# A change to a kernel

A Trainium2 kernel in raw Bass. Each change is traced through the code before it is run; then its result is given, and at the end why.

## The inputs

From the reference program:

~~~python
kernel_name = 'mk_audio_tower_d1_tok_aud1d512_r4_f5ffe8'
~~~

The reference program's inputs, by name, type and shape:

~~~text
x: float32 [64, 4000]
L0_attn_W_in: float32 [644, 128]
L0_attn_conv_w: float32 [384, 1, 4]
L0_attn_conv_b: float32 [384]
L0_attn_dt_bias: float32 [4]
L0_attn_A_log: float32 [4]
L0_attn_D: float32 [4]
L0_attn_norm_w: float32 [256]
L0_attn_W_out: float32 [128, 256]
L0_ffn_gate_w: float32 [128, 16]
L0_ffn_w1: float32 [16, 128, 512]
L0_ffn_b1: float32 [16, 512]
L0_ffn_w2: float32 [16, 512, 128]
L0_ffn_b2: float32 [16, 128]
L0_ffn_sw1: float32 [128, 512]
L0_ffn_sb1: float32 [512]
L0_ffn_sw2: float32 [512, 128]
L0_ffn_sb2: float32 [128]
~~~

## The kernel

This version passes the check below. Parts that the changes do not touch are left out, as marked.

~~~python
from contextlib import ExitStack
import numpy as np
import concourse.bass as bass
from concourse import mybir
F32 = mybir.dt.float32
F16 = mybir.dt.float16
BF16 = mybir.dt.bfloat16
I32 = mybir.dt.int32
U32 = mybir.dt.uint32
ALU = mybir.AluOpType
ACT = mybir.ActivationFunctionType
AX = mybir.AxisListType
B, S = 64, 33
HOP = 128
NBLK = S + 1
TOK = 3 * S
T = -(-B // 3)
PAIRS = T // 2
BANKS = -(-T // 4)
PAIR = 2 * TOK
NTOK = B * S
D, DIN, NST, NH, HD = 128, 256, 64, 4, 64
E, HID, HC = 16, 512, 4
CAP = NTOK // E
EPS = 1e-5
MAIN = 128
LEFT = CAP - MAIN
NL = E * LEFT
SLOTB = 16
SLOTA = -(-CAP // SLOTB)
ROW = D + E
GROUPS = 3
BIG = 4096.0
VALUE0 = T * TOK // 2
XCUT = ((0, 2), (2, 6), (6, 12), (12, 17), (17, 22))
AHEAD = 12
NORM1 = ((0, 8), (8, 16), (16, T))
NORM2 = ((0, 14), (14, 20), (20, T))
DIGITS = 15
WORK = 7500
QUARTER = E // 4
SEGC = 15
SEGS = -(-T * NH // SEGC)
def program(nc, a):
    ctx = ExitStack()
    with ctx:
        def sb(name, shape, dt=F32):
            return ctx.enter_context(nc.sbuf_tensor(name, shape, dt))
        def sem(name):
            return ctx.enter_context(nc.semaphore(name))
        xT = sb("xT", [128, 2, T * TOK])
        wtok = sb("wtok", [128, 2 * D])
        w_in = sb("w_in", [128, 644])
        w_out_raw = sb("w_out_raw", [128, 2, D])
        w_out = sb("w_out", [128, 2, D])
# ... lines 56 to 61 left out
        later, upto = seg[:, 0:TOK], seg[:, TOK:TOK + S]
        ident = sb("ident", [128, 128])
        ones = sb("ones", [128, TOK])
        gate_w = sb("gate_w", [128, E])
# ... lines 66 to 74 left out
        def const(n):
            nonlocal at
            at += n
            return consts[:, at - n:at]
# ... lines 79 to 100 left out
        half_neg = sb("half_neg", [TOK, T])
        share = sb("share", [128, 1])
        eps2 = sb("eps2", [TOK, 2])
        dtw = sb("dtw", [TOK, 6, T * NH])
        dt_x, dt_abs, dt_exp, dt_log, dt, decay = (dtw[:, n, :] for n in range(6))
        rms = sb("rms", [TOK, 2, T])
        exp_a = sb("exp_a", [TOK, NH])
        work = sb("work", [128, WORK])
        used = [0]
        def carve(p, *shape):
            n = int(np.prod(shape))
            used[0] += n
            assert used[0] <= WORK
            ap = work[0:p, used[0] - n:used[0]]
            names = "abcd"[:len(shape)]
            if len(shape) == 1:
                return ap
            return ap.rearrange(f"p ({' '.join(names)}) -> p {' '.join(names)}", **dict(zip(names[1:], shape[1:])))
        taps3 = carve(128, 3, PAIR)
        tap1 = carve(128, 3, PAIR)
        conv = carve(128, 3, PAIR)
        xs2 = carve(128, 2, 2, PAIR)
        bs = carve(NST, 2, PAIR)
        cs = carve(NST, 2, PAIR)
        zs = carve(128, 2, PAIR)
        xrow = carve(TOK, 2, DIN)
        g_tri = carve(TOK, 2, TOK)
        gm = carve(TOK, 2, NH, TOK)
        ysk = carve(128, 2, PAIR)
        yg = carve(128, 2, 2, PAIR)
        ysq2 = carve(128, 2, PAIR)
        ysq = carve(128, PAIR)
        ysq_last = carve(128, 2, PAIR)
        samples = xT[:, :, :].rearrange("p k n -> p (k n)")
        decays = samples[0:TOK, 0:T * NH * S].rearrange("p (t n) -> p t n", n=S)
        spread = table[:, :, :].rearrange("p t c -> p (t c)")[:, 0:T * NH * S].rearrange("p (t n) -> p t n", n=S)
        used[0] = 0
        got = carve(128, E + 2, ROW)
        ys = carve(128, 4, D)
        yl = carve(NL, 2, D)
        hid = carve(128, 2, HC, PAIR)
        stage = carve(TOK, 2, 2, D)
        xe = xT[:, 0, 0:E * CAP].rearrange("p (e c) -> p e c", e=E)
        ye = uT[:, 0:E * CAP].rearrange("p (e c) -> p e c", e=E)
        mx = sb("mx", [TOK, T])
        den = sb("den", [TOK, T])
        rden = sb("rden", [TOK, T])
        ex = sb("ex", [TOK, T, E])
        prob = sb("prob", [TOK, 8 * GROUPS, E])
        pse = sb("pse", [128, GROUPS, TOK])
        hits = xT[:, 1, 0:2 * GROUPS * TOK].bitcast(F16)[:, 0:3 * GROUPS * TOK]\
            .rearrange("p (k g n) -> p k g n", k=3, g=GROUPS)
        cnt = sb("cnt", [128, 3], F16)
        met = sb("met", [128, 3])
        digit_i = sb("digit_i", [128, DIGITS + 1, 4], I32)
        cand = sb("cand", [128, 4], I32)
        settled = sb("settled", [128, 4], I32)
        digit = sb("digit", [128, 1])
        digit_bits = sb("digit_bits", [128, 1], I32)
        same16 = sb("same16", [128, 128], F16)
        m6 = sb("m6", [128, 2, GROUPS, TOK])
        ge = sb("ge", [128, GROUPS, TOK])
        rank = sb("rank", [128, 2, GROUPS, TOK])
        tot = sb("tot", [128, 6])
        pre = sb("pre", [128, 6])
        off = sb("off", [128, 6])
        pos = sb("pos", [128, GROUPS, TOK])
        pos_i = sb("pos_i", [TOK, E, T], I32)
        pa_i = sb("pa_i", [TOK, E, T], I32)
        pb_i = sb("pb_i", [TOK, E, T], I32)
        pa_h = sb("pa_h", [TOK, E, T], F16)
        pb_h = sb("pb_h", [TOK, E, T], F16)
        iota_t = sb("iota_t", [TOK, SLOTB, T], F16)
        value16 = sb("value16", [TOK, T], F16)
        slide16 = sb("slide16", [128, SLOTB + MAIN], F16)
        sel16 = sb("sel16", [128, NL], F16)
        hotV = o[:, :, :].rearrange("p t c -> p (t c)")[:, 0:T * E * SLOTA // 2].bitcast(F16)\
            .rearrange("p (e n t) -> p e n t", e=E, n=SLOTA)
        hotA = xT[0:TOK, 1, 0:T * E * SLOTA // 2].bitcast(F16).rearrange("p (e n t) -> p e n t", e=E, n=SLOTA)
        hotB = u[:, :, :].rearrange("p t c -> p (t c)").bitcast(F16).rearrange("p (e n t) -> p e n t", e=E, n=SLOTB)
        dg = sb("dg", [QUARTER * SLOTA, 4, QUARTER, SLOTB], F16)
        dgl = sb("dgl", [QUARTER * SLOTA, NL], F16)
        idx = sb("idx", [128, E], U32)
        idx_l = sb("idx_l", [NL, 2], U32)
        idx_lf = sb("idx_lf", [NL, 1])
        idx_rowf = sb("idx_rowf", [NL, NL])
        eqm = sb("eqm", [NL, NL])
        eqe = sb("eqe", [NL, NL])
        dup = sb("dup", [NL, 4])
        idx_s = sb("idx_s", [NL, 1], U32)
        sc_l = sb("sc_l", [NL, E + 1])
        yel = sb("yel", [128, NL])
        ps = ctx.enter_context(nc.psum_tensor("ps", [128, 8, 512], F32))
        psf = ps[:, :, :].rearrange("p b n -> p (b n)")
        x_ld = {c: sem(f"x_ld{c}") for c, _ in XCUT}
        ld = {n: sem("ld_" + n) for n in (
            "wtok", "w_in", "cols", "rows", "tri", "seg", "ident", "w_out", "gate", "sw1", "sw2",
            "sb2", "biases", "w1", "w2", "consts")}
        h_mm, h_sb, st_a = sem("h_mm"), sem("h_sb"), sem("st_a")
        var_ok, pow_ok, u_ok, uT_mm, uT_sb = sem("var_ok"), sem("pow_ok"), sem("u_ok"), sem("uT_mm"), sem("uT_sb")
        dt_mm, dtx_ok, log_ok, dec_ok, spread_ok, seg_mm, seg_ok, lm_ok = (sem(n) for n in (
            "dt_mm", "dtx_ok", "log_ok", "dec_ok", "spread_ok", "seg_mm", "seg_ok", "lm_ok"))
        v_step, a_step, p_step = sem("v_step"), sem("a_step"), sem("p_step")
        ua_ok, u2a_ok, shift_ok = sem("ua_ok"), sem("u2a_ok"), sem("shift_ok")
        prep_v, prep_p, exp_a_ok = sem("prep_v"), sem("prep_p"), sem("exp_a_ok")
        x_mm, bc_mm, z_mm, y_mm, xtr_mm, g_mm, o_mm = (sem(n) for n in (
            "x_mm", "bc_mm", "z_mm", "y_mm", "xtr_mm", "g_mm", "o_mm"))
        taps, gtri_ok, sk_ok, sq_ok, xrow_ok, o_sb = (sem(n) for n in (
            "taps", "gtri_ok", "sk_ok", "sq_ok", "xrow_ok", "o_sb"))
        bc_ok, yg_ok, xs_ok, zs_ok, gm_ok, ysq_ok = (sem(n) for n in (
            "bc_ok", "yg_ok", "xs_ok", "zs_ok", "gm_ok", "ysq_ok"))
        conv_ok, tap1_zero, ysq_last_ok = sem("conv_ok"), sem("tap1_zero"), sem("ysq_last_ok")
        tap_v, tap0_ok, ms_ok, rms_ok = (sem(n) for n in ("tap_v", "tap0_ok", "ms_ok", "rms_ok"))
        h2_ok, st2_ok, u2_ok, u2T_mm, u2T_sb, hb_ok = (sem(n) for n in (
            "h2_ok", "st2_ok", "u2_ok", "u2T_mm", "u2T_sb", "hb_ok"))
        lg_mm, sm_v, sm_a, prob_ok, pT_mm, pT_sb, tab_st = (sem(n) for n in (
            "lg_mm", "sm_v", "sm_a", "prob_ok", "pT_mm", "pT_sb", "tab_st"))
        cmp_ok, cnt_mm, srch_v, l1_mm, hid_ok, l2_mm, stg_ok = (sem(n) for n in (
            "cmp_ok", "cnt_mm", "srch_v", "l1_mm", "hid_ok", "l2_mm", "stg_ok"))
        out_st = [sem("out_st0"), sem("out_st1")]
        tot_ok, off_mm, pos_ok, posT_mm, hot_ok, lst_mm = (sem(n) for n in (
            "tot_ok", "off_mm", "pos_ok", "posT_mm", "hot_ok", "lst_mm"))
        zero_ok, odd_st = sem("zero_ok"), sem("odd_st")
        added, joined = [sem("added0"), sem("added1")], sem("joined")
        hot_a = sem("hot_a")
        dg_ok, idx_mm, idx_ok, dgl_ok = sem("dg_ok"), sem("idx_mm"), sem("idx_ok"), sem("dgl_ok")
        left_idx_ok = sem("left_idx_ok")
        got_ld = [sem(f"got_ld{n}") for n in range(E + 2)]
        xe_mm, xe_sb, e1_mm, e1_ok, e2_mm, ye_ok, yt_mm, ys_ok = (sem(n) for n in (
            "xe_mm", "xe_sb", "e1_mm", "e1_ok", "e2_mm", "ye_ok", "yt_mm", "ys_ok"))
        yel_ok, left_ok, left_mm, dup_ok = sem("yel_ok"), sem("left_ok"), sem("left_mm"), sem("dup_ok")
        table_dram = nc.dram_tensor("table_dram", (T * TOK, ROW), F32).ap()
        out = a["out"]
        odd_dram = nc.dram_tensor("odd_dram", (NTOK, D), F32).ap()
        block = ctx.enter_context(nc.Block())
        def tile_of(ap, t, n=1):
            return ap[:, bass.ds(t * TOK, n * TOK)]
        def by_seq(ap):
            return ap.rearrange("p (s k) -> p s k", k=S)
        def pair(i):
            return not isinstance(i, int) or 0 <= i < PAIRS
        def steady(eng, block_):
            with eng.Fori(0, (PAIRS - 4) // 2) as r:
                for q in range(2):
                    block_(2 * r + (3 + q), (3 + q) % 2)
            for i in range(3 + 2 * ((PAIRS - 4) // 2), PAIRS + 2):
                block_(i, i % 2)
        def seg_part(c):
            return slice(c * SEGC, min((c + 1) * SEGC, T * NH))
        def seg_bank(c):
            return ps[0:TOK, (4, 7, 5)[c % 3], 0:S * (min((c + 1) * SEGC, T * NH) - c * SEGC)]
        def first_pair(i):
            return isinstance(i, int) and i == 0
        def last(i):
            return isinstance(i, int) and i == PAIRS - 1
        def ps_h(t, n=1):
            return psf[0:TOK, bass.ds(t * 128, n * 128)]
        XA, XB, BC = ps[:, 0, 0:PAIR], ps[:, 0, PAIR:2 * PAIR], ps[:, 1, 0:PAIR]
        Z = ps[:, 2, 0:2 * PAIR]
        G = ps[0:TOK, 3, 0:2 * TOK].rearrange("p (j k) -> p j k", j=2)
        Y = ps[:, 5, 0:2 * PAIR].rearrange("p (c n) -> p c n", c=2)
        XR = ps[0:TOK, 6, :].rearrange("p (j c) -> p j c", j=2)
        O = ps[0:TOK, 7, 0:2 * (D + 1)].rearrange("p (j c) -> p j c", j=2)
        @block.sync
        def _(sp):
            for dst, name, key in (
                    (wtok[:, :], "wtok", "wtok"), *((xT[:, :, c * TOK:n * TOK], c, n) for c, n in XCUT), (w_in[:, :], "w_in", "w_in"),
                    (ident[:, :], "ident", "ident"), (rows[:, :], "rows", "rows"), (tri[:, :], "tri", "tri"),
                    (seg[:, :], "seg", "seg"), (cols[:, :], "cols", "cols"),
                    (w_out_raw[:, :, :], "w_out", "w_out"), (gate_w[:, :], "gate_w", "gate"),
                    (consts[:, :], "consts", "consts"), (sw1[:, :], "sw1", "sw1"), (sw2[:, :, :], "sw2", "sw2"),
                    (sb2[:, :], "sb2", "sb2"), (biases[:, :], "biases", "biases"),
                    (w1[:, :, :], "w1", "w1"), (w2[:, :, :], "w2", "w2")):
                if isinstance(name, int):
                    sp.dma_start(dst, a["xT"][:, :, name * TOK:key * TOK]).then_inc(x_ld[name], 16)
                    continue
                sp.dma_start(dst, a[name]).then_inc(ld[key], 16)
            sp.wait_ge(zero_ok, 1)
            sp.dma_start(odd_dram.rearrange("(p r) c -> p r c", r=B // 2),
                         zero[0:NTOK // (B // 2), :].unsqueeze(1).broadcast_to([NTOK // (B // 2), B // 2, D])).then_inc(odd_st, 16)
            sp.wait_ge(prob_ok, 2)
            sp.dma_start(table_dram.rearrange("(t p) c -> p t c", p=TOK), table[:, :, :]).then_inc(tab_st, 16)
            with sp.Fori(0, PAIRS // 2) as i:
                for q in range(2):
                    sp.wait_ge(stg_ok, 2 * i + q + 1)
                    sp.dma_start(out[bass.ds((2 * i + q) * PAIR, PAIR), :].rearrange("(j p) c -> p j c", p=TOK),
                                 stage[:, q, :, :]).then_inc(out_st[q], 16)
            sp.wait_ge(stg_ok, PAIRS)
            sp.dma_start(out[(PAIRS - 1) * PAIR:NTOK - S, :], stage[:, 0, 0, :]).then_inc(out_st[0], 16)
            sp.dma_start(out[NTOK - S:NTOK, :], stage[0:S, 0, 1, :]).then_inc(out_st[0], 16)
        @block.tensor
        def _(pe):
            def project(p):
                if pair(p) and pair(p - 1):
                    pe.wait_ge(taps, 3 * p)
                if pair(p):
                    pe.matmul(BC, w_in[:, 512:640], tile_of(uT, 2 * p, 2), start=True, stop=True).then_inc(bc_mm, 1)
                    for dst, c in ((XA, 256), (XB, 384)):
                        mm = pe.matmul(dst, w_in[:, c:c + 128], tile_of(uT, 2 * p, 2), start=True, stop=True)
                    mm.then_inc(x_mm, 1)
            def block_mm(i, q):
                if pair(i):
                    if pair(i - 1):
                        pe.wait_ge(gtri_ok, i)
                    pe.wait_ge(bc_ok, i + 1)
                    for j in range(2):
                        mm = pe.matmul(G[:, j, :], bs[:, q, j * TOK:(j + 1) * TOK], cs[:, q, j * TOK:(j + 1) * TOK],
                                       start=True, stop=True)
                    mm.then_inc(g_mm, 1)
                project(i + 2)
                if pair(i):
                    pe.wait_ge(xs_ok, i + 1)
                    for j in range(2):
                        for c in range(2):
                            mm = pe.transpose(XR[:, j, c * 128:(c + 1) * 128], xs2[:, q, c, j * TOK:(j + 1) * TOK],
                                              ident[:, :])
                    mm.then_inc(xtr_mm, 1)
                    if pair(i - 1):
                        pe.wait_ge(zs_ok, i)
                    for c in range(2):
                        mm = pe.matmul(Z[:, c * PAIR:(c + 1) * PAIR], w_in[:, c * 128:(c + 1) * 128],
                                       tile_of(uT, 2 * i, 2), start=True, stop=True)
                    mm.then_inc(z_mm, 1)
                if pair(i - 2):
                    pe.wait_ge(yg_ok, i - 1)
                    if last(i - 2):
                        pe.wait_ge(ysq_last_ok, 1)
                    else:
                        pe.wait_ge(ysq_ok, i - 1)
                    if pair(i - 3):
                        pe.wait_ge(o_sb, i - 2)
                    for j in range(2):
                        for c in range(2):
                            pe.matmul(O[:, j, 0:D], yg[:, q, c, j * TOK:(j + 1) * TOK], w_out[:, c, :],
                                      start=(c == 0), stop=(c == 1))
                        if last(i - 2):
                            for c in range(2):
                                mm = pe.matmul(O[:, j, D:D + 1], ysq_last[:, c, j * TOK:(j + 1) * TOK], share[:, :],
                                               start=(c == 0), stop=(c == 1))
                        else:
                            mm = pe.matmul(O[:, j, D:D + 1], ysq[:, j * TOK:(j + 1) * TOK], share[:, :],
                                           start=True, stop=True)
                    mm.then_inc(o_mm, 1)
                if pair(i):
                    pe.wait_ge(gm_ok, i + 1)
                    pe.wait_ge(xrow_ok, i + 1)
                    if pair(i - 1):
                        pe.wait_ge(sk_ok, i)
                    for j in range(2):
                        for hh in range(NH):
                            mm = pe.matmul(Y[64 * (hh % 2):64 * (hh % 2) + 64, hh // 2, j * TOK:(j + 1) * TOK],
                                           xrow[:, j, hh * HD:(hh + 1) * HD], gm[:, j, hh, :], start=True, stop=True)
                    mm.then_inc(y_mm, 1)
            pe.wait_ge(ld["wtok"], 16)
            for t in range(T):
                if t in x_ld:
                    pe.wait_ge(x_ld[t], 16)
                for half in range(2):
                    mm = pe.matmul(ps_h(t), xT[:, half, t * TOK:(t + 1) * TOK], wtok[:, half * D:(half + 1) * D],
                                   start=(half == 0), stop=(half == 1))
                mm.then_inc(h_mm, 1)
            pe.wait_ge(ld["ident"], 16)
            def turn_tiles(t0, t1, src, even, odd, turned, alone=0):
                for t in range(t0, t1):
                    if t < alone:
                        pe.wait_ge(even, t + 1)
                    elif t % 2:
                        pe.wait_ge(odd, (t - alone) // 2 + 1)
                    else:
                        pe.wait_ge(even, alone + (t - alone) // 2 + 1)
                    pe.transpose(psf[:, t * 128:t * 128 + TOK], src[:, t, 0:D], ident[0:TOK, 0:TOK]).then_inc(turned, 1)
            for k, (t0, t1) in enumerate(NORM1):
                pe.wait_ge(h_sb, -(-t1 // 4))
                turn_tiles(t0, t1, u, u_ok, ua_ok, uT_mm)
                if k == 0:
                    pe.wait_ge(ld["w_in"], 16)
                    pe.wait_ge(uT_sb, 2)
                    project(0)
                for t in range(t0, t1):
                    pe.wait_ge(uT_sb, t // 4 + 1)
                    mm = pe.matmul(ps[0:TOK, 6, t * NH:(t + 1) * NH], tile_of(uT, t), w_in[:, 640:644],
                                   start=True, stop=True)
            mm.then_inc(dt_mm, 1)
            project(1)
            pe.wait_ge(dtx_ok, 1)
            pe.wait_ge(ld["seg"], 16)
            for c in range(SEGS):
                pe.wait_ge(spread_ok, c + 1)
                if c >= 3:
                    pe.wait_ge(seg_ok, c - 2)
                pe.matmul(seg_bank(c), later, spread[:, seg_part(c), :].rearrange("p t n -> p (t n)"),
                          start=True, stop=True).then_inc(seg_mm, 1)
            pe.wait_ge(prep_v, 1)
            for i in range(3):
                block_mm(i, i % 2)
            steady(pe, block_mm)
            def l1(p):
                for c in range(HC):
                    mm = pe.matmul(ps[:, 2 * (p % 2) + c // 2, (c % 2) * PAIR:(c % 2 + 1) * PAIR],
                                   sw1[:, c * 128:(c + 1) * 128], tile_of(uT, 2 * p, 2), start=True, stop=True)
                mm.then_inc(l1_mm, 1)
            def l2(p):
                pe.wait_ge(hid_ok, p + 1)
                if p >= 2:
                    pe.wait_ge(stg_ok, p - 1)
                for j in range(2):
                    for c in range(HC):
                        mm = pe.matmul(ps[0:TOK, 4 + p % 2, j * D:(j + 1) * D], hid[:, p % 2, c, j * TOK:(j + 1) * TOK],
                                       sw2[:, c, :], start=(c == 0), stop=(c == HC - 1))
                mm.then_inc(l2_mm, 1)
            pe.wait_ge(ld["gate"], 16)
            pe.wait_ge(zs_ok, PAIRS)
            pe.wait_ge(yg_ok, PAIRS)
            turn_tiles(*NORM2[0], table, u2_ok, u2a_ok, u2T_mm, NORM2[0][1])
            for t in range(T):
                if t == 8:
                    turn_tiles(*NORM2[1], table, u2_ok, u2a_ok, u2T_mm, NORM2[0][1])
                if t == 14:
                    turn_tiles(*NORM2[2], table, u2_ok, u2a_ok, u2T_mm, NORM2[0][1])
                pe.wait_ge(u2T_sb, t // 4 + 1)
                mm = pe.matmul(ps[0:TOK, 6, t * E:(t + 1) * E], tile_of(uT, t), gate_w[:, :], start=True, stop=True)
            mm.then_inc(lg_mm, 1)
            pe.wait_ge(ld["sw1"], 16)
            l1(0)
            pe.wait_ge(prob_ok, 1)
            for g in range(GROUPS):
                mm = pe.transpose(ps[:, 7, g * TOK:(g + 1) * TOK],
                                  prob[:, 8 * g:8 * g + 8, :].rearrange("p t e -> p (t e)"), ident[0:TOK, 0:TOK])
            mm.then_inc(pT_mm, 1)
            l1(1)
            pe.wait_ge(ld["sw2"], 16)
            pe.wait_ge(prep_p, 9)
            pe.wait_ge(pT_sb, 1)
            for m in range(DIGITS):
                pe.wait_ge(cmp_ok, m + 1)
                pe.matmul(ps[:, 7, 0:3], same16[:, :], cnt[:, :], start=True, stop=True).then_inc(cnt_mm, 1)
                if m % 2:
                    l1(m // 2 + 2)
                else:
                    l2(m // 2)
            l1(9)
            pe.wait_ge(tot_ok, 1)
            pe.matmul(ps[:, 7, 0:6], same_e, pre[:, :], start=True, stop=False)
            pe.matmul(ps[:, 7, 0:6], below, tot[:, :], start=False, stop=True).then_inc(off_mm, 1)
            l2(8)
            pe.wait_ge(pos_ok, 1)
            for g in range(GROUPS):
                mm = pe.transpose(ps[0:TOK, 6, g * 128:(g + 1) * 128], pos[:, g, :], ident[:, :])
            mm.then_inc(posT_mm, 1)
            l1(10)
            l2(9)
            def lists(k, t0, t1):
                es = slice(QUARTER * k, QUARTER * (k + 1))
                for t in range(t0, t1):
                    mm = pe.matmul(ps[0:QUARTER * SLOTA, 6 + k % 2, 0:QUARTER * SLOTB],
                                   hotV[:, es, :, t].rearrange("p e n -> p (e n)"),
                                   hotB[:, es, :, t].rearrange("p e n -> p (e n)"), start=(t == 0), stop=(t == T - 1))
                return mm
            def index_column(k):
                pe.wait_ge(dg_ok, k + 1)
                if k == 2:
                    pe.wait_ge(idx_ok, 1)
                if k == 3:
                    pe.wait_ge(left_idx_ok, 1)
                for b in range(SLOTB):
                    mm = pe.matmul(ps[:, 2 + k % 2, 0:QUARTER], slide16[0:QUARTER * SLOTA, SLOTB - b:SLOTB - b + MAIN],
                                   dg[:, k, :, b], start=(b == 0), stop=(b == SLOTB - 1))
                mm.then_inc(idx_mm, 1)
            def left_column(n):
                pe.wait_ge(dgl_ok, n)
                if n > 1:
                    pe.wait_ge(idx_ok, 3)
                rows_ = dgl[:, 0:n * NL // 2]
                mm = pe.matmul(ps[0:n * NL // 2, 4 - n, 16:17], rows_, sel16[0:QUARTER * SLOTA, 0:1], start=True, stop=True)
                if n > 1:
                    mm = pe.matmul(ps[0:NL, 4 - n, 32:32 + NL], sel16[0:QUARTER * SLOTA, :], rows_, start=True, stop=True)
                mm.then_inc(idx_mm, 1)
            for k in range(4):
                pe.wait_ge(hot_ok, k + 1)
                if k == 3:
                    left_column(1)
                if k:
                    lists(k, 0, T // 2)
                    index_column(k - 1)
                    mm = lists(k, T // 2, T)
                else:
                    mm = lists(k, 0, T)
                mm.then_inc(lst_mm, 1)
            index_column(3)
            left_column(2)
            l2(10)
            pe.wait_ge(ld["w1"], 16)
            pe.wait_ge(ld["w2"], 16)
            def first_left(n):
                pe.wait_ge(got_ld[E + n], 16)
                item = n * (E // 2 + 1)
                if n:
                    pe.wait_ge(xe_sb, item - 1)
                m = NL // 2 * (n + 1)
                pe.transpose(ps[:, 7 - item % 2, 0:m], got[0:m, E + n, 0:D], ident[0:m, 0:m]).then_inc(xe_mm, 1)
            def first(e):
                item = e + 1 + e // (E // 2)
                pe.wait_ge(got_ld[e], 16)
                if item >= 2:
                    pe.wait_ge(xe_sb, item - 1)
                pe.transpose(ps[:, 7 - item % 2, 128:256], got[:, e, 0:D], ident[:, :]).then_inc(xe_mm, 1)
            def layer1(e):
                pe.wait_ge(xe_sb, e + 2 + e // (E // 2))
                if e >= 2:
                    pe.wait_ge(e1_ok, e - 1)
                elif e:
                    pe.wait_ge(dup_ok, 1)
                b = 2 * (e % 2)
                for c in range(HC):
                    mm = pe.matmul(ps[:, b + c // 2, (c % 2) * CAP:(c % 2 + 1) * CAP], w1[:, e, c * 128:(c + 1) * 128],
                                   xe[:, e, :], start=True, stop=True)
                mm.then_inc(e1_mm, 1)
            def layer2(e):
                pe.wait_ge(e1_ok, e + 1)
                if e >= 2:
                    pe.wait_ge(ys_ok, e - 1)
                for c in range(HC):
                    mm = pe.matmul(ps[:, 4 + e % 2, 0:CAP], w2[:, e, c * D:(c + 1) * D], hid[:, e % 2, c, 0:CAP],
                                   start=(c == 0), stop=(c == HC - 1))
                mm.then_inc(e2_mm, 1)
            def turn(e):
                pe.wait_ge(ye_ok, e + 1)
                if e >= 2:
                    pe.wait_ge(ys_ok, e - 1)
                pe.transpose(ps[:, 4 + e % 2, 256:384], ye[:, e, 0:MAIN], ident[:, :]).then_inc(yt_mm, 1)
            first_left(0)
            first(0)
            for e in range(E):
                if e + 1 == E // 2:
                    first_left(1)
                if e + 1 < E:
                    first(e + 1)
                layer1(e)
                if e:
                    layer2(e - 1)
                if e >= 2:
                    turn(e - 2)
            layer2(E - 1)
            turn(E - 2)
            turn(E - 1)
            pe.wait_ge(yel_ok, 1)
            pe.transpose(ps[0:NL, 6, 0:D], yel[:, :], ident[:, :]).then_inc(yt_mm, 1)
            pe.wait_ge(left_ok, 1)
            pe.matmul(ps[0:NL, 6, 256:256 + D], eqm[:, :], yl[:, 0, :], start=True, stop=True).then_inc(left_mm, 1)
        @block.scalar
        def _(act):
# ... lines 552 to 564 left out
            def swish_bc(p, q):
                if pair(p):
                    act.wait_ge(conv_ok, 2 * p + 1)
                    if pair(p - 2):
                        act.wait_ge(g_mm, p - 1)
                    act.activation(bs[:, q, :], conv[0:NST, 2, :], ACT.Silu)
                    act.activation(cs[:, q, :], conv[NST:2 * NST, 2, :], ACT.Silu).then_inc(bc_ok, 1)
            def swish_x(p, q):
                if pair(p):
                    act.wait_ge(conv_ok, 2 * p + 2)
                    if pair(p - 2):
                        act.wait_ge(sk_ok, p - 1)
                        act.wait_ge(xtr_mm, p - 1)
                    act.activation(xs2[:, q, :, :], conv[:, 0:2, :], ACT.Silu).then_inc(xs_ok, 1)
            def block_act(i, q):
# ... lines 580 to 587 left out
                if pair(i):
# ... lines 589 to 591 left out
                    act.activation(zs[:, :, :].rearrange("p c n -> p (c n)"), Z, ACT.Silu).then_inc(zs_ok, 1)
                if pair(i - 1) and not last(i - 1):
                    act.wait_ge(yg_ok, i)
                    if pair(i - 2):
# ... lines 596 to 602 left out
            def keep_h(g):
                n = min(4, T - 4 * g)
                act.wait_ge(h_mm, 4 * g + n)
                act.activation(h[:, 4 * g:4 * g + n, :].rearrange("p t c -> p (t c)"), ps_h(4 * g, n), ACT.Copy)\
                   .then_inc(h_sb, 1)
            def normalise(t0, t1, src, dst, ok):
                for t in range(t0 + 1, t1, 2):
                    act.activation(dst[:, t, 0:D], src[:, t, :], ACT.Identity, scale=rstd[:, t:t + 1],
                                   bias=shift[:, t:t + 1]).then_inc(ok, 1)
            def keep_turned(g, turned, kept):
                n = min(4, T - 4 * g)
                act.wait_ge(turned, 4 * g + n)
                act.activation(tile_of(uT, 4 * g, n).rearrange("p (t c) -> p t c", t=n),
                               psf[:, g * 512:g * 512 + n * 128].rearrange("p (t c) -> p t c", t=n)[:, :, 0:TOK],
                               ACT.Copy).then_inc(kept, 1)
# ... lines 618 to 638 left out
            act.wait_ge(a_step, 1)
            act.activation(zs[:, 0, 0:1], ident[:, 0:1], ACT.Ln, bias=1.0).then_inc(a_step, 1)
            act.activation(exp_a[:, :], a_log, ACT.Exp).then_inc(exp_a_ok, 1)
            act.wait_ge(dtx_ok, 1)
# ... lines 643 to 664 left out
            def gelu(p, q):
                act.wait_ge(l1_mm, p + 1)
                for c in range(HC):
                    g_ = act.activation(hid[:, q, c, :], ps[:, 2 * q + c // 2, (c % 2) * PAIR:(c % 2 + 1) * PAIR],
                                        ACT.Gelu_apprx_tanh, bias=sb1[:, c:c + 1])
                g_.then_inc(hid_ok, 1)
            act.activation(hid[:, 0, 0, 0:1], ident[:, 0:1], ACT.Gelu_apprx_tanh).then_inc(a_step, 1)
            act.wait_ge(a_step, 5)
            with act.Fori(0, PAIRS // 2) as i:
# ... lines 674 to 694 left out
        def _(pool):
# ... lines 696 to 703 left out
            def root(k, t0, t1):
                pool.wait_ge(var_ok, k)
                pool.tensor_tensor(rstd[:, t0:t1], s_var[:, t0:t1], half_neg[:, t0:t1], ALU.pow).then_inc(pow_ok, 1)
# ... lines 707 to 714 left out
            def last_add(p, k):
                if pair(p):
                    cc = (slice(2, 3), slice(0, 2))[k]
                    pool.wait_ge(taps, 3 * p + (1, 3)[k])
                    if pair(p - 1):
                        pool.wait_ge((bc_ok, xs_ok)[k], p)
                    pool.tensor_tensor(conv[:, cc, :], taps3[:, cc, :], tap1[:, cc, :], ALU.add).then_inc(conv_ok, 1)
# ... lines 722 to 724 left out
            def scale_decays(p):
                if pair(p):
                    pool.wait_ge(seg_ok, min((8 * p + 7) // SEGC + 1, SEGS) if isinstance(p, int) else SEGS)
                    part = decays[:, bass.ds(2 * NH * p, 2 * NH), :]
                    pool.tensor_tensor(part, part, dt[:, bass.ds(2 * NH * p, 2 * NH)].unsqueeze(2)
                                       .broadcast_to([TOK, 2 * NH, S]), ALU.mult).then_inc(lm_ok, 1)
            def block_pool(i, q):
# ... lines 732 to 739 left out
                last_add(i + 2, 0)
                if pair(i - 1) and not last(i - 1):
                    pool.wait_ge(sq_ok, i)
                    if pair(i - 2):
# ... lines 744 to 774 left out
            def fetch(e):
                pool.wait_ge(idx_ok, e // QUARTER + 1)
                pool.indirect_dma_start(got[:, e, :], None, table_dram, bass.IndirectOffsetOnAxis(idx[:, e:e + 1], 0))\
                    .then_inc(got_ld[e], 16)
            def fetch_left(n):
                pool.wait_ge(left_idx_ok, n + 1)
                m = NL // 2 * (n + 1)
                pool.indirect_dma_start(got[0:m, E + n, :], None, table_dram, bass.IndirectOffsetOnAxis(idx_l[0:m, n:n + 1], 0))\
                    .then_inc(got_ld[E + n], 16)
# ... lines 784 to 809 left out
        def _(dve):
            done = [0]
            def chain(ins):
                done[0] += 1
                ins.then_inc(v_step, 1)
                dve.wait_ge(v_step, done[0])
            def earlier_taps(p):
                if pair(p):
                    for n in range(2, 4):
                        for k, c in enumerate((2, 0, 1)):
                            if n == 2:
                                dve.wait_ge(tap0_ok, 2 * p + 1 + (k > 0))
                            else:
                                dve.wait_ge(tap_v, 3 * p + k + 1)
                            dst, src = by_seq(taps3[:, c, :]), by_seq((XA, XB, BC)[c])
                            dve.scalar_tensor_tensor(dst[:, :, n:S], src[:, :, 0:S - n],
                                                     conv_w[:, 4 * c + 3 - n:4 * c + 4 - n], dst[:, :, n:S],
                                                     ALU.mult, ALU.add).then_inc(tap_v if n < 3 else taps, 1)
# ... lines 828 to 868 left out
            def variance(t0, t1):
                me, qe, mo, qo = (stats[:, t0:t1, k] for k in (1, 2, 4, 5))
                m_, s_, d_, q_, v_ = (ap[:, t0:t1] for ap in (mean, s_sum, s_dif, s_sq, s_var))
                dve.tensor_tensor(d_, me, mo, ALU.subtract)
                dve.tensor_tensor(s_, me, mo, ALU.add)
                chain(dve.tensor_tensor(q_, qe, qo, ALU.add))
                dve.tensor_scalar(m_, s_, 0.5, None, ALU.mult)
                dve.tensor_scalar(q_, q_, 1.0 / D, EPS, ALU.mult, ALU.add)
                chain(dve.scalar_tensor_tensor(d_, d_, 0.25, d_, ALU.mult, ALU.mult))
                dve.tensor_tensor(v_, q_, d_, ALU.add).then_inc(var_ok, 1)
            def normalise(k, t0, t1, src, dst, ok, shared=True):
                dve.wait_ge(pow_ok, k)
                if shared:
                    dve.scalar_tensor_tensor(shift[:, t0:t1], mean[:, t0:t1], -1.0, rstd[:, t0:t1], ALU.mult, ALU.mult)\
                        .then_inc(shift_ok, 1)
                for t in range(t0, t1, 2 if shared else 1):
                    dve.tensor_scalar(dst[:, t, 0:D], src[:, t, :], mean[:, t:t + 1], rstd[:, t:t + 1],
                                      ALU.subtract, ALU.mult).then_inc(ok, 1)
# ... lines 887 to 953 left out
            def add_rows(p):
                dve.wait_ge(l2_mm, p + 1)
                if p >= 2:
                    dve.wait_ge(out_st[p % 2], 16 * (p // 2))
                dve.tensor_tensor(stage[:, p % 2, :, :].rearrange("p j c -> p (j c)"), ps[0:TOK, 4 + p % 2, 0:2 * D],
                                  h[:, 2 * p:2 * p + 2, :].rearrange("p j c -> p (j c)"), ALU.add).then_inc(stg_ok, 1)
# ... lines 960 to 1015 left out
            def hot_quarter(k):
                es = slice(QUARTER * k, QUARTER * (k + 1))
                hot = lambda ap, n: ap[:, es, :].unsqueeze(2).broadcast_to([TOK, QUARTER, n, T])
                number = lambda n: iota_t[:, 0:n, :].unsqueeze(1).broadcast_to([TOK, QUARTER, n, T])
                dve.tensor_tensor(hotA[:, es, :, :], hot(pa_h, SLOTA), number(SLOTA), ALU.is_equal).then_inc(hot_a, 1)
                dve.tensor_tensor(hotB[:, es, :, :], hot(pb_h, SLOTB), number(SLOTB), ALU.is_equal)
                dve.wait_ge(hot_a, k + 1)
                dve.tensor_tensor(hotV[:, es, :, :].rearrange("p e n t -> p (e n) t"),
                                  hotA[:, es, :, :].rearrange("p e n t -> p (e n) t"),
                                  value16[:, :].unsqueeze(1).broadcast_to([TOK, QUARTER * SLOTA, T]), ALU.mult)\
                    .then_inc(hot_ok, 1)
            def quarter_index(k):
                dve.wait_ge(idx_mm, k + 1 + (k >= 2))
                dve.tensor_scalar(idx[:, QUARTER * k:QUARTER * (k + 1)], ps[:, 2 + k % 2, 0:QUARTER], float(VALUE0), None,
                                  ALU.add).then_inc(idx_ok, 1)
            def left_values(n):
                dve.wait_ge(dg_ok, 2 * n + 2)
                dve.tensor_copy(dgl[:, :].rearrange("p (k e r) -> p k e r", k=4, e=QUARTER)[:, 2 * n:2 * n + 2, :, :],
                                dg[:, 2 * n:2 * n + 2, :, 0:LEFT]).then_inc(dgl_ok, 1)
            def left_index(n):
                dve.wait_ge(idx_mm, 3 * n + 3)
                m = NL // 2 * (n + 1)
                dve.tensor_scalar(idx_l[0:m, n:n + 1], ps[0:m, 3 - n, 16:17], float(VALUE0), None, ALU.add)\
                    .then_inc(left_idx_ok, 1)
# ... lines 1040 to 1060 left out
            def take_left(n):
                item, half = n * (E // 2 + 1), NL // 2
                dve.wait_ge(xe_mm, item + 1)
                dve.tensor_copy(xe[:, n * E // 2:(n + 1) * E // 2, MAIN:CAP],
                                ps[:, 7 - item % 2, n * half:(n + 1) * half].rearrange("p (e r) -> p e r", e=E // 2))\
                    .then_inc(xe_sb, 1)
            def take(e):
                item = e + 1 + e // (E // 2)
                dve.wait_ge(xe_mm, item + 1)
                dve.tensor_copy(xe[:, e, 0:MAIN], ps[:, 7 - item % 2, 128:256]).then_inc(xe_sb, 1)
            def bias2(e):
                dve.wait_ge(e2_mm, e + 1)
                dve.tensor_scalar(ye[:, e, :], ps[:, 4 + e % 2, 0:CAP], b2[:, e:e + 1], None, ALU.add).then_inc(ye_ok, 1)
            def scale(e):
                dve.wait_ge(yt_mm, e + 1)
                if e >= 4:
                    dve.wait_ge(added[e % 2], 16 * (e // 2 - 1))
                dve.tensor_scalar(ys[:, e % 4, :], ps[:, 4 + e % 2, 256:384], got[:, e, D + e:D + e + 1], None,
                                  ALU.mult).then_inc(ys_ok, 1)
# ... lines 1080 to 1102 left out
def constants():
# ... lines 1104 to 1113 left out
    parts = [
        same, below,
        np.tile([k * 4.0 ** (DIGITS - 1 - m) if m < DIGITS else 0.0 for m in range(DIGITS + 1) for k in range(4)], (128, 1)),
        np.tile(np.arange(16.0), (128, 1)),
# ... lines 1118 to 1124 left out
    return {
        "wtok": wtok.reshape(2, HOP, HOP).transpose(1, 0, 2).reshape(128, 2 * D),
        "tri": tri,
        "seg": np.concatenate([seq & (r[:, None] > r[None, :]), r[:, None] % S <= np.arange(S)[None, :]],
                              axis=1).astype(np.float32),
        "ident": np.eye(128, dtype=np.float32),
        "consts": np.concatenate([np.asarray(p, np.float32) for p in parts], axis=1),
    }
def layout(i):
# ... lines 1134 to 1140 left out
    return {
        "xT": np.stack([blocks[:, k:k + S].transpose(2, 0, 1).reshape(HOP, T * TOK) for k in range(2)], axis=1),
        "w_in": i["L0_attn_W_in"].T,
        "cols": cols,
        "rows": np.tile(np.concatenate([i["L0_attn_dt_bias"], i["L0_attn_A_log"]]), (TOK, 1)),
# ... lines 1146 to 1149 left out
        "sb2": np.tile(i["L0_ffn_sb2"], (TOK, 1)),
# ... lines 1151 to 1155 left out
def kernel(**inputs):
    import concourse.bacc as bacc
    from concourse.bass_utils import run_bass_kernel_spmd
    nc = bacc.Bacc("TRN2", target_bir_lowering=False, num_devices=1)
    arrays = layout({k: np.asarray(v) for k, v in inputs.items()}) | constants()
    arrays = {k: np.ascontiguousarray(v) for k, v in arrays.items()}
    aps = {k: nc.dram_tensor("in_" + k, v.shape, F32, kind="ExternalInput").ap() for k, v in arrays.items()}
    aps["out"] = nc.dram_tensor("out_rows", (NTOK + NL, D), F32, kind="ExternalOutput").ap()
    program(nc, aps)
    r = run_bass_kernel_spmd(nc, [{"in_" + k: v for k, v in arrays.items()}], core_ids=[0])
    return r.results[0]["out_rows"][:NTOK].reshape(B, S, D)
~~~

## The check

Each version is built for the chip and then run in the instruction-level simulator with its race detector on. The run must end, and the outputs must be finite and agree with the reference within bounds. A version can fail by a data race, a semaphore race, a deadlock, NaN or inf, wrong values, a read of memory that it has not written, or a refusal by the build. The simulator fills memory that was never written with NaN and refuses most reads of bytes that still belong to an earlier tile.

## Change 1, to the kernel above

~~~diff
--- before.py
+++ after.py
@@ -298,6 +298,9 @@
                     for dst, c in ((XA, 256), (XB, 384)):
                         mm = pe.matmul(dst, w_in[:, c:c + 128], tile_of(uT, 2 * p, 2), start=True, stop=True)
                     mm.then_inc(x_mm, 1)
+            def keep_warm(n):
+                for _ in range(n):
+                    pe.matmul(ps[:, 4, 0:128], w_in[:, 0:128], w_in[:, 128:256], start=True, stop=True)
             def block_mm(i, q):
                 if pair(i):
                     if pair(i - 1):
@@ -321,6 +324,8 @@
                         mm = pe.matmul(Z[:, c * PAIR:(c + 1) * PAIR], w_in[:, c * 128:(c + 1) * 128],
                                        tile_of(uT, 2 * i, 2), start=True, stop=True)
                     mm.then_inc(z_mm, 1)
+                if pair(i) and pair(i - 2):
+                    keep_warm(2)
                 if pair(i - 2):
                     pe.wait_ge(yg_ok, i - 1)
                     if last(i - 2):
@@ -342,6 +347,8 @@
                                            start=True, stop=True)
                     mm.then_inc(o_mm, 1)
                 if pair(i):
+                    if pair(i - 2):
+                        keep_warm(2)
                     pe.wait_ge(gm_ok, i + 1)
                     pe.wait_ge(xrow_ok, i + 1)
                     if pair(i - 1):
~~~

### Trace

1. The diff, in order.
 - Hunk 1 adds `keep_warm(n)`: n matmuls into `ps[:, 4, 0:128]` (bank 4, 512 bytes per partition), operands `w_in[:, 0:128]` and `w_in[:, 128:256]`, no semaphore.
 - Hunk 2 calls `keep_warm(2)` after the Z matmuls when `pair(i) and pair(i - 2)`.
 - Hunk 3 calls `keep_warm(2)` after the O matmuls, before `pe.wait_ge(gm_ok, i + 1)`, under the same condition.

2. Trips. T = 22, PAIRS = 11. Straight calls are i = 0, 1, 2; `steady` loops 3 times for i = 3..8, then runs i = 9..12. At i = 0 and 1 `pair(i - 2)` is false. At i = 2 it is true for the first time. A loop expression is not an int, so `pair` returns True, correct for 3..8. At 9 and 10 the calls run; at 11 and 12 `pair(i)` is false. Nine blocks, four matmuls each, 36 in total.

3. Are the operands legal and written? `w_in` is [128, 644] F32, so both slices are [128, 128]; the output is [128, 128] fp32 in one bank, written by TensorE. The load is awaited by `pe.wait_ge(ld["w_in"], 16)` at k == 0, before `project(0)`. No printed line writes `w_in` again, and Z already reads columns 0:256. Closed.

4. Do the calls disturb an increment? `mm.then_inc(z_mm, 1)` and `mm.then_inc(o_mm, 1)` stand before the calls, and `keep_warm` assigns no `mm`. No count changes and no wait is added, so no new cycle is possible.

5. Who else uses bank 4 inside the pair loop? XA and XB take bank 0, BC 1, Z 2, G 3, Y 5, XR 6, O 7. Bank 4 is the one left over. Parts of the other engines' block functions are left out; the printed view names give no bank 4 reader there.

6. Earlier users of bank 4: the `ps_h` tiles and the first transposes, t = 16..19. `keep_h` group 4 reads tiles 16..19, and `pe.wait_ge(h_sb, -(-t1 // 4))` reaches 6 with t1 = 22. The `keep_turned` group 4 is covered by `pe.wait_ge(uT_sb, t // 4 + 1)`, value 5 at t = 16 and 6 at t = 20. Both precede `block_mm(0)`.

7. The segment sums are the harder case. SEGS = 6, and `seg_bank` cycles (4, 7, 5), so bank 4 holds c = 0 and c = 3. At c = 5 the PE waits only for `seg_ok` 3, which covers c = 0, 1, 2. Could the read of c = 3 still run at i = 2 when `keep_warm` writes bank 4? No direct wait for `seg_ok` 4 is printed on the PE.

8. Follow that through its neighbours. c = 5 sits in bank 5, and Y, also bank 5, is written at i = 0; c = 4 sits in bank 7, and O is written at i = 2. The PE passes `prep_v`, `bc_ok` 1, `xs_ok` 1, `gm_ok` 1 and `xrow_ok` 1 before the first Y. The version before the change passes a race check, so some chain through these orders the read of c = 5 before Y(0). The reader's lines are left out, but a single `seg_ok` counted by value (`seg_ok, c - 2`) implies reads taken in c order, so c = 3 is read before c = 5. The Trainium skill's PSUM page states that ScalarE and VectorE queues are strict FIFO. `keep_warm` at i = 2 follows Y(0) and Y(1) on the PE, so it inherits that ordering. This closes by inference from the printed counts.

9. Writes on the same engine: seg c = 3, then `keep_warm`, then later `turn_tiles(*NORM2[1])` (tiles 16..19) and `l2(p)` with even p. The TensorE page says matmuls start and complete in program order, so these land in turn, and the dummies use the same full-array tile each time.

10. Could leftover data or written bits leak? `start=True` clears the whole bank's bits and overwrites. No accumulation group is open in bank 4: seg products are single matmuls and `l2` groups begin with `start=(c == 0)`. The O groups in bank 7 are complete between the calls, and bank 4's zero region does not touch them. The dummy result is read by nobody before being overwritten.

11. Weighing. Operands are loaded, shapes are legal, counts are untouched, and later users reset the bank. The riskiest access is the first `keep_warm` write to bank 4 at i = 2 against the read of segment c = 3; it is closed by the ordering that Y(0) in bank 5 already requires for c = 5. The forecast is a pass, with the unseen segment reader as the remaining doubt.

Verdict before the run: it passes the check (chance of passing: 93 in 100).

### Result

The version passed the check. It also gave the right result on a Trainium2 chip.

## Why change 1 passed

A near version produced NaN or inf:

~~~text
NonfiniteError: w_in has 129 nan elements, 0.19683837890625%
~~~

From that version to this one:

~~~diff
--- before.py
+++ after.py
@@ -301,5 +301,5 @@
             def keep_warm(n):
                 for _ in range(n):
-                    pe.matmul(ps[:, 4, :], ident[:, 0:64].bitcast(BF16), w_in[:, 0:256].bitcast(BF16), start=True, stop=True)
+                    pe.matmul(ps[:, 4, 0:128], w_in[:, 0:128], w_in[:, 128:256], start=True, stop=True)
             def block_mm(i, q):
                 if pair(i):
~~~

The added matmuls produce a result that nobody uses, so the risk lies in what they read and where they write. The operands are `w_in[:, 0:128]` and `w_in[:, 128:256]`, read as the F32 values that the DMA loaded and that `pe.wait_ge(ld["w_in"], 16)` awaits. The Z matmuls already read those same columns.

The near version read `w_in[:, 0:256].bitcast(BF16)`. That makes 128 × 512 = 65536 two-byte elements, and 129 of 65536 is the printed 0.19683837890625%. The view splits each fp32 word, so half of the elements are low mantissa bits taken as a bf16 number. About one such pattern in 256 has an all-ones exponent, so some 128 NaN or inf patterns among 32768 low halves are likely; the count fits. The message shows that the check rejects non-finite values in an operand, although the product is unused. Loaded F32 weights contain no such values.

The write goes to bank 4, which no printed view of the pair loop uses. Later users overwrite what they read: `turn_tiles(*NORM2[1], ...)` for tiles 16 to 19, then `l2` with `start=(c == 0)`. The Trainium skill's TensorE page says matmuls complete in program order, which orders these writes.

The trace in hindsight. The forecast was right. Step 3 decided it on the operand side: the columns are loaded, awaited and already read as F32 by Z. Steps 5 to 9 closed the bank side. 

The recount agrees: T = 22, PAIRS = 11, calls at i = 2 to 10, nine blocks of four matmuls, 36 in all; SEGS = 6 with bank 4 holding c = 0 and c = 3.

Step 8 rests on left-out lines: the reader of the segment banks is not printed, and its order was inferred from `seg_ok` counts. The pass settles that doubt for the simulator's race detector; the separate chip run shows a right result there, not the unseen ordering. Step 5 likewise relied on the printed view names.

To carry over. When matmuls whose result is discarded are added to keep the PE busy, check that their operands are finite in the dtype they are read as, since an fp32 tensor bitcast to bf16 can hold NaN patterns, and check that their PSUM bank is free at each call.
